# A change to a kernel

A Trainium2 kernel in raw Bass. Each change is traced through the code before it is run; then its result is given, and at the end why.

## The inputs

The reference program's inputs, by name, type and shape:

~~~text
L0_attn_a_x: float32 [2, 1024, 512]
L0_attn_a_w_in: float32 [2560, 512]
L0_attn_a_w_out: float32 [512, 512]
L0_attn_b_Wq1: float32 [512, 512]
L0_attn_b_Wq2: float32 [512, 512]
L0_attn_b_Wk: float32 [512, 512]
L0_attn_b_Wv: float32 [512, 512]
L0_attn_b_Wlam: float32 [512, 16]
L0_attn_b_Wo: float32 [512, 512]
L0_ffn_w_gate_up: float32 [4096, 512]
L0_ffn_w_proj: float32 [512, 2048]
~~~

## The kernel

This version passes the check below. Parts that the changes do not touch are left out, as marked.

~~~python
from contextlib import ExitStack
import concourse.bass as bass
from concourse import mybir
F32 = mybir.dt.float32
F32R = mybir.dt.float32r
BF16 = mybir.dt.bfloat16
F16 = mybir.dt.float16
ALU = mybir.AluOpType
ACT = mybir.ActivationFunctionType
AX = mybir.AxisListType
ds = bass.ds
P = 128
D = 512
NB, S = 2, 1024
NT = NB * S
BLK = 512
NBLK = NT // BLK
TPB = BLK // P
KT = D // P
# ... lines 20 to 22 left out
HID = 4 * D
MT = HID // P
GROUP = 64
# ... lines 26 to 28 left out
class Steps:
    def __init__(self, eng, sem, per=0, before=0, turn=0):
        self.eng, self.sem, self.per, self.before, self.turn, self.k = eng, sem, per, before, turn, 0
    def did(self, ins):
        ins.then_inc(self.sem, 1)
        self.k += 1
        return ins
    def value(self):
        return self.before + self.turn * self.per + self.k
    def settle(self):
        self.eng.wait_ge(self.sem, self.value())
class Norm:
    def __init__(self, nc, ctx, tag, core, rows=None):
        sem = lambda n: ctx.enter_context(nc.semaphore(f"{tag}_{n}"))
        sb = lambda n, w, dt=F32: ctx.enter_context(nc.sbuf_tensor(f"{tag}_{n}", [P, w], dt))
        self.core = core
        self.stats_seen = sem("stats_seen")
        self.var_ready, self.root_ready = sem("var_ready"), sem("root_ready")
        self.rows_ready, self.turned, self.high_stored, self.stored = (
            sem("rows_ready"), sem("turned"), sem("high_stored"), sem("stored"))
        self.stats, self.mv = sb("stats", TPB * 6), sb("mv", TPB * 2)
        self.var, self.root, self.inv = sb("var", TPB), sb("root", TPB), sb("inv", TPB)
        self.rows = rows or [sb(f"rows{i}", D) for i in range(2)]
    def dve(self, v, blk, turn, split):
        eng = v.eng
        x = self.core["x"]
        for t in range(TPB):
            v.did(eng.bn_stats(self.stats[:, 6 * t:6 * t + 6], x[:, ds(blk * (TPB * D) + t * D, D)]))
        v.settle()
        eng.sem_inc(self.stats_seen, 1)
        for t in range(TPB):
            v.did(eng.bn_aggr(self.mv[:, 2 * t:2 * t + 2], self.stats[:, 6 * t:6 * t + 6]))
        v.settle()
        v.did(eng.tensor_scalar(self.var[:, :], self.mv[:, 1:2 * TPB:2], LN_EPS,
                                (1.0 / (UP * UP)) if split else 1.0, ALU.add, ALU.mult))
        v.settle()
        eng.sem_inc(self.var_ready, 1)
        eng.wait_ge(self.root_ready, turn + 1)
        v.did(eng.reciprocal(self.inv[:, :], self.root[:, :]))
        v.settle()
        for t in range(TPB):
            if t >= 2:
                eng.wait_ge(self.turned, turn * TPB + t - 1)
            eng.tensor_scalar(self.rows[t % 2][:, :], x[:, ds(blk * (TPB * D) + t * D, D)],
                              self.mv[:, 2 * t:2 * t + 1], self.inv[:, t:t + 1],
                              ALU.subtract, ALU.mult).then_inc(self.rows_ready, 1)
        if split:
            for t in range(TPB):
                eng.wait_ge(self.high_stored, turn * TPB + t + 1)
                eng.tensor_tensor(self.half(blk, 1, t), self.bank(t), self.half(blk, 0, t),
                                  ALU.subtract).then_inc(self.stored, 1)
    def half(self, blk, which, t):
        h = self.core["hT16"]
        return h[:, ds(blk * (2 * KT * BLK) + which * KT * BLK, KT * BLK)].rearrange(
# ... lines 83 to 85 left out
    def act(self, eng, blk, turn, split):
        eng.wait_ge(self.var_ready, turn + 1)
        eng.activation(self.root[:, :], self.var[:, :], ACT.Sqrt).then_inc(self.root_ready, 1)
        for t in range(TPB):
            eng.wait_ge(self.turned, turn * TPB + t + 1)
            if split:
                eng.activation(self.half(blk, 0, t), self.bank(t), ACT.Copy).then_inc(self.high_stored, 1)
            else:
                h = self.core["hT"][:, ds(blk * (KT * BLK), KT * BLK)].rearrange(
                    "p (k t) -> p k t", k=KT)[:, :, t * P:(t + 1) * P]
                eng.activation(h, self.bank(t), ACT.Copy).then_inc(self.stored, 1)
    def pe(self, eng, turn):
        for t in range(TPB):
            eng.wait_ge(self.rows_ready, turn * TPB + t + 1)
            if t >= 2:
                eng.wait_ge(self.stored, turn * TPB + t - 1)
            for k in range(KT):
                last = eng.transpose(self.bank(t)[:, k, :], self.rows[t % 2][:, k * P:(k + 1) * P],
                                     self.core["ident"][:, :])
            last.then_inc(self.turned, 1)
def phase_start(nc, core, x_in):
    with ExitStack() as ctx:
        sem = lambda n: ctx.enter_context(nc.semaphore(n))
        loaded = [sem(f"x_loaded{i}") for i in range(NBLK)]
        zeroed, const_ready, vec, ones_ready = sem("zeroed"), sem("const_ready"), sem("s_vec"), sem("ones_ready")
        norm = Norm(nc, ctx, "n0", core)
        block = ctx.enter_context(nc.Block())
        @block.sync
        def _(sp):
            for i in range(NBLK):
                sp.dma_start(core["x"][:, i * TPB * D:(i + 1) * TPB * D].rearrange("p (t d) -> p t d", t=TPB),
# ... lines 117 to 119 left out
        def _(pool):
            pool.memset(core["ident"][:, :], 0.0).then_inc(zeroed, 1)
            pool.memset(core["ones"][:, :], 1.0).then_inc(ones_ready, 1)
            pool.memset(core["headones"][:, :], 0.0).then_inc(zeroed, 1)
            pool.memset(core["groupones"][:, :], 0.0).then_inc(zeroed, 1)
            pool.wait_ge(zeroed, 3)
            pool.affine_select(out=core["ident"][:, :], in_=core["ident"][:, :], compare_op=ALU.not_equal,
                               fill=1.0, base=0, pattern=[[-1, P]], channel_multiplier=1).then_inc(const_ready, 1)
        @block.vector
        def _(dve):
            v = Steps(dve, vec)
            dve.wait_ge(zeroed, 3)
            dve.wait_ge(const_ready, 1)
            for g in range(P // HD):
                v.did(dve.memset(core["headones"][g * HD:(g + 1) * HD, g * HD:(g + 1) * HD], 1.0))
            for g in range(P // HD):
                lo = g // 2 * GROUP
                v.did(dve.memset(core["groupones"][g * HD:(g + 1) * HD, lo:lo + GROUP], 1.0))
            v.did(dve.memset(core["two"][:, :], 2.0))
            v.did(dve.memset(core["eps"][:, :], RMS_EPS))
            v.did(dve.memset(core["eps_up"][:, :], RMS_EPS / (UP * UP)))
            v.did(dve.memset(core["keep"][:, :], 1.0))
            v.settle()
            for b in range(NB):
                v.did(dve.memset(core["keep"][:, b * (NBLK // NB):b * (NBLK // NB) + 1], 0.0))
            for i in range(NBLK):
                dve.wait_ge(loaded[i], 16)
                norm.dve(v, i, i, False)
        @block.scalar
        def _(act):
            for i in range(NBLK):
                norm.act(act, i, i, False)
        @block.tensor
        def _(pe):
            pe.wait_ge(const_ready, 1)
            for i in range(NBLK):
                if i:
                    pe.wait_ge(norm.stored, i * TPB)
                norm.pe(pe, i)
PROJ = ("q", "k", "v", "a", "g")
COL = {n: i * D for i, n in enumerate(PROJ)}
def phase_gated(nc, core, w_inT, w_outT, w_guT, w_pT):
    with ExitStack() as ctx:
        sem = lambda n: ctx.enter_context(nc.semaphore("a_" + n))
        sb = lambda n, w, dt=F32: ctx.enter_context(nc.sbuf_tensor("a_" + n, [P, w], dt))
        win, wout = sb("win", KT * 5 * D), sb("wout", KT * D)
        q_sb, qq, k_sb, a_sb = sb("q", BLK), sb("qq", BLK), sb("k", BLK), sb("a", BLK)
        v_sb = [sb(f"v{i}", BLK) for i in range(2)]
        g_sb = [sb(f"g{i}", BLK) for i in range(2)]
        a_first, run = sb("a_first", BLK), sb("run", BLK, BF16)
        prefix, t1, t2 = sb("prefix", BLK), sb("t1", BLK), sb("t2", BLK)
        root = qq
# ... lines 172 to 191 stand in the diff
        NQ = 3
        QB = KT * NQ
        block = ctx.enter_context(nc.Block())
        W = core["W"]
        @block.sync
        def _(sp):
# ... lines 198 to 204 stand in the diff
                for c in range(KT):
                    for j in range(NQ):
                        n = c * NQ + j
                        sp.wait_ge(w_cast, i * QB + n + 1)
                        if j < 2:
# ... lines 210 to 318 stand in the diff
            v.did(dve.memset(a_first[:, :], 0.0))
            v.did(dve.memset(run[:, :], 1.0))
            for c in range(KT):
                v.did(dve.memset(states[c][:, :], 0.0))
# ... lines 323 to 354 stand in the diff
                    did(dve.tensor_copy(a_first[:, 0:BLK:CH], a_sb[:, 0:BLK:CH]))
                    settle()
                    did(dve.memset(a_sb[:, 0:BLK:CH], 0.0))
                    settle()
                    did(dve.tensor_tensor_scan(prefix[:, :], a_sb[:, :], a_first[:, :], 0.0, ALU.mult, ALU.add))
                    settle()
                    dve.sem_inc(a_used, 1)
# ... lines 362 to 367 stand in the diff
                    did(dve.tensor_tensor_scan(t2[:, :], run[:, :], t1[:, :], 0.0, ALU.mult, ALU.add))
                    settle()
                    did(dve.tensor_tensor(states[c][:, 0:1], states[c][:, NCH:NCH + 1],
                                          core["keep"][:, ds(i, 1)], ALU.mult))
                    did(dve.tensor_copy(ends[:, 0:NCH], prefix[:, CH - 1:BLK:CH]))
                    settle()
                    did(dve.tensor_tensor(ends[:, NCH:], ends[:, 0:NCH], t2[:, CH - 1:BLK:CH], ALU.mult))
                    settle()
                    did(dve.tensor_tensor_scan(states[c][:, 1:NCH + 1], ends[:, 0:NCH], ends[:, NCH:],
                                               states[c][:, 0:1], ALU.mult, ALU.add))
                    settle()
# ... lines 379 to 391 stand in the diff
                    did(dve.tensor_tensor(t1[:, :], t1[:, :], t2[:, :], ALU.mult))
                    settle()
                    did(dve.tensor_tensor(t1[:, :], t1[:, :], vc[:, :], ALU.subtract))
                    settle()
# ... lines 396 to 413 stand in the diff
        sb = lambda n, w, dt=F32: ctx.enter_context(nc.sbuf_tensor(f"{tag}_{n}", [P, w], dt))
        h = sb("h", MT * BLK)
        hi, lo = sb("hi", MT * BLK, F16), sb("lo", MT * BLK, F16)
        sg = [sb(f"sg{i}", BLK) for i in range(2)]
        sq = [sb(f"sq{i}", BLK) for i in range(2)]
        acc, rinv = sb("acc", BLK), sb("rinv", BLK)
        made_up, gated, hidden, squared, sq_added = (
            sem("made_up"), sem("gated"), sem("hidden"), sem("squared"), sem("sq_added"))
        summed, rooted, scaled, high, low = sem("summed"), sem("rooted"), sem("scaled"), sem("high"), sem("low")
        down, added, vec, stored = sem("down"), sem("added"), sem("s_vec"), sem("stored")
        quarter_loaded = [sem(f"quarter_loaded{q}") for q in range(4)]
        down_loaded = sem("down_loaded")
        norm = Norm(nc, ctx, tag + "n", core) if out is None else None
        bank = core["banks"]
        W, hT = core["W"], core["hT16"]
        block = ctx.enter_context(nc.Block())
        @block.tensor
        def _(pe):
            pe.sem_inc(hidden, 2)
            with pe.Fori(0, NBLK) as i:
                for m in range(MT):
                    g, u = bank[m % 2 * 2], bank[m % 2 * 2 + 1]
                    pe.wait_ge(hidden, i * MT + m + 1)
                    if out is not None and m % 4 == 0:
                        pe.wait_ge(quarter_loaded[m // 4], 32)
                    if m == 1:
                        pe.wait_ge(rooted, i + 1)
                    for dst, col in ((g, m * P), (u, HID + m * P)):
                        for k in range(KT):
                            for half in range(2):
                                last = pe.matmul(dst[:, :], W[:, k * 2 * HID + col:k * 2 * HID + col + P],
                                                 hT[:, ds(i * (2 * KT * BLK) + (half * KT + k) * BLK, BLK)],
                                                 start=(k + half == 0), stop=(k == KT - 1 and half == 1))
                    last.then_inc(made_up, 1)
                pe.wait_ge(sq_added, i * MT + MT)
                pe.wait_ge(hidden, i * MT + MT + 2)
                pe.matmul(bank[2][:, :], core["ones"][:, :], acc[:, :], start=True, stop=True).then_inc(summed, 1)
                if out is not None:
                    pe.wait_ge(down_loaded, 16)
                for m in range(MT):
                    pe.wait_ge(high, i * MT + m + 1)
                    pe.wait_ge(low, i * MT + m + 1)
                    for t in range(TPB):
                        if m == 0:
                            pe.wait_ge(added, i * TPB + t + 1)
                        for half, src in enumerate((hi, lo)):
                            last = pe.matmul(bank[4 + t][:, :], src[:, m * BLK + t * P:m * BLK + (t + 1) * P],
                                             W[:, KT * 2 * HID + m * D:KT * 2 * HID + (m + 1) * D],
                                             start=(m + half == 0), stop=(m == MT - 1 and half == 1))
                        if m == MT - 1:
                            last.then_inc(down, 1)
                if norm:
                    pe.wait_ge(added, i * TPB + 2 * TPB)
                    norm.pe(pe, i)
                    pe.wait_ge(norm.stored, i * TPB + TPB)
        def square(act, i, m):
            act.wait_ge(hidden, i * MT + m + 3)
            act.wait_ge(sq_added, i * MT + m - 1) if m >= 2 else None
            act.activation(sq[m % 2][:, :], h[:, m * BLK:(m + 1) * BLK], ACT.Square).then_inc(squared, 1)
        @block.scalar
        def _(act):
            act.sem_inc(rooted, 1)
            with act.Fori(0, NBLK) as i:
# ... lines 477 to 485 left out
                act.activation(rinv[:, :], bank[2][:, :], ACT.Sqrt, bias=core["eps_up"][:, 0:1],
                               scale=1.0 / (HID * UP * UP)).then_inc(rooted, 1)
                for m in range(MT):
                    act.wait_ge(scaled, i * MT + m + 1)
                    act.activation(hi[:, m * BLK:(m + 1) * BLK], h[:, m * BLK:(m + 1) * BLK],
                                   ACT.Copy).then_inc(high, 1)
                if norm:
                    norm.act(act, i, i, False)
        @block.vector
        def _(dve):
            dve.sem_inc(added, TPB)
            with dve.Fori(0, NBLK) as i:
                v = Steps(dve, vec, per=(1 + TPB + (2 * TPB + 2 if norm else 0)), turn=i)
                def add_square(m):
# ... lines 500 to 502 left out
                    else:
                        dve.wait_ge(sq_added, i * MT + m)
                        dve.tensor_tensor(acc[:, :], acc[:, :], sq[m % 2][:, :], ALU.add).then_inc(sq_added, 1)
                for m in range(MT):
                    dve.wait_ge(gated, i * MT + m + 1)
                    dve.scalar_tensor_tensor(h[:, m * BLK:(m + 1) * BLK], bank[m % 2 * 2 + 1][:, :], 1.0 / UP,
                                             sg[m % 2][:, :], ALU.mult, ALU.mult).then_inc(hidden, 1)
# ... lines 510 to 515 left out
                for m in range(MT + 1):
                    if m < MT:
                        hm = h[:, m * BLK:(m + 1) * BLK]
                        dve.tensor_tensor(hm, hm, rinv[:, :], ALU.mult).then_inc(scaled, 1)
                    if m:
                        a, b = (m - 1) * BLK, m * BLK
                        dve.wait_ge(high, i * MT + m)
                        dve.tensor_tensor(lo[:, a:b], h[:, a:b], hi[:, a:b], ALU.subtract).then_inc(low, 1)
                for t in range(TPB):
                    dve.wait_ge(down, i * TPB + t + 1)
                    xt = core["x"][:, ds(i * (TPB * D) + t * D, D)]
                    v.did(dve.scalar_tensor_tensor(xt, bank[4 + t][:, :], 1.0 / UP, xt, ALU.mult, ALU.add))
                    v.settle()
                    dve.sem_inc(added, 1)
                if norm:
                    norm.dve(v, i, i, False)
                assert v.k == v.per, v.k
        gu = W[:, 0:KT * 2 * HID].rearrange("p (k n) -> p k n", k=KT)
        gu_dram = core["W_dram"][:, 0:KT * 2 * HID].rearrange("p (k n) -> p k n", k=KT)
        if out is None:
            @block.sync
            def _(sp):
                sp.dma_start(core["W_dram"], W[:, :]).then_inc(stored, 16)
                sp.wait_ge(stored, 16)
        else:
            @block.sync
            def _(sp):
                for q in range(4):
                    for part in range(2):
                        cols = slice(part * HID + q * D, part * HID + (q + 1) * D)
                        sp.dma_start(gu[:, :, cols], gu_dram[:, :, cols]).then_inc(quarter_loaded[q], 16)
                sp.dma_start(W[:, KT * 2 * HID:], core["W_dram"][:, KT * 2 * HID:]).then_inc(down_loaded, 16)
                with sp.Fori(0, NBLK) as i:
                    sp.wait_ge(added, i * TPB + 2 * TPB)
                    sp.dma_start(out[ds(i * BLK, BLK), :].rearrange("(t p) d -> p t d", p=P),
                                 core["x"][:, ds(i * (TPB * D), TPB * D)].rearrange("p (t d) -> p t d", t=TPB)
                                 ).then_inc(stored, 16)
                sp.wait_ge(stored, 16 * NBLK)
CQ = S // BLK
QT = S // P
HPT = P // HD
# ... lines 557 to 563 left out
def phase_attention(nc, core, wq1, wq2, wk, wv, wlam, wo):
    with ExitStack() as ctx:
        sem = lambda n: ctx.enter_context(nc.semaphore("b_" + n))
        sb = lambda n, w, dt=F32: ctx.enter_context(nc.sbuf_tensor("b_" + n, [P, w], dt))
# ... lines 568 to 573 left out
        v_rows, lamT, yT = sb("v_rows", S), sb("lamT", S), sb("yT", S)
        prob = [sb(f"prob{i}", BLK) for i in range(2 * HPT)]
        bias = [sb(f"bias{i}", BLK, F32R) for i in range(2 * HPT)]
# ... lines 577 to 582 left out
        w_loaded = [sem(f"w_loaded{i}") for i in range(4)]
        lam_loaded, wo_loaded = sem("lam_loaded"), sem("wo_loaded")
        staged = [sem(f"staged{i}") for i in range(3)]
        lam_w_ready, proj_done, high_done, low_done, vl_done = (
            sem("lam_w_ready"), sem("proj_done"), sem("high_done"), sem("low_done"), sem("vl_done"))
        v_turned, v_ready, row_done, row_max = sem("v_turned"), sem("v_ready"), sem("row_done"), sem("row_max")
        neg_ready, neg_turned, negT_ready, bias_ready = (
            sem("neg_ready"), sem("neg_turned"), sem("negT_ready"), sem("bias_ready"))
        scored, exped, weighed = sem("scored"), sem("exped"), sem("weighed")
        y_taken, y_ready, out_done, out_added = sem("y_taken"), sem("y_ready"), sem("out_done"), sem("out_added")
        vec, nvec, const_ready, pconst = sem("s_vec"), sem("s_nvec"), sem("const_ready"), sem("pconst")
        norm = Norm(nc, ctx, "n2", core, rows=[rden, part])
        bank, x, hT = core["banks"], core["x"], core["hT"]
# ... lines 596 to 607 left out
        def _(sp):
            sp.dma_start(lam_all[:, :].rearrange("p (k n) -> p k n", k=KT),
                         wlam.rearrange("(k p) n -> p k n", p=P)).then_inc(lam_loaded, 16)
            with sp.Fori(0, NB) as b:
                with sp.Fori(0, HT) as h:
                    r = sp.snap(b * HT + h)
                    def weights(n, w):
                        sp.dma_start(wsl[n][:, :].rearrange("p (k n) -> p k n", k=KT),
                                     w.rearrange("(k p) n -> p k n", p=P)[:, :, ds(h * P, P)]
                                     ).then_inc(w_loaded[n], 16)
                    for n, w in enumerate((wk, wq1, wv, wq2)):
                        weights(n, w)
                    for which in range(3):
                        sp.wait_ge(low_done, r * 3 * CQ + (which + 1) * CQ)
                        for quarter in range(4):
                            is_low = quarter % 2 if which == 0 else quarter // 2
                            src = (low if is_low else high)[which % 2]
                            for hh in range(HPT):
                                sp.dma_start(
                                    stacked(which, hh, 0, S)[quarter * HD:(quarter + 1) * HD, :].bitcast(F32),
                                    src[hh * HD:(hh + 1) * HD, :].bitcast(F32)).then_inc(staged[which], 16)
                    sp.wait_ge(out_done, r * QT + 1)
                    sp.dma_start(wo_sl[:, :], wo[ds(h * P, P), :]).then_inc(wo_loaded, 16)
        @block.tensor
        def _(pe):
            pe.sem_inc(out_done, 1)
            with pe.Fori(0, NB) as b:
                with pe.Fori(0, HT) as h:
                    r = pe.snap(b * HT + h)
                    R, T = pe.snap(r * (2 * NR)), pe.snap(r * (2 * TILES))
                    for u in range(PROJS):
                        name, c = ORDER[u // CQ], u % CQ
                        if u == 0:
                            pe.wait_ge(out_added, r * QT + 1)
# ... lines 642 to 645 left out
                        if c == 0:
                            if name != "lam":
                                pe.wait_ge(w_loaded[W_AT[name]], r * 16 + 16)
# ... lines 649 to 651 left out
                        for k in range(KT):
                            last = pe.matmul(bank[u % 4], w[:, k * P:(k + 1) * P],
                                             hT[:, ds(b * (CQ * KT * BLK) + (c * KT + k) * BLK, BLK)],
                                             start=(k == 0), stop=(k == KT - 1))
                        last.then_inc(proj_done, 1)
                    for c in range(CQ):
                        pe.wait_ge(vl_done, r * 4 + c + 1)
                        for t in range(TPB):
                            last = pe.transpose(bank[6 + c][:, t * P:(t + 1) * P],
                                                vT[c][:, t * P:(t + 1) * P], core["ident"][:, :])
                        last.then_inc(v_turned, 1)
                    def row(w, n):
# ... lines 664 to 672 left out
                        for j in range(2):
                            hh = 2 * pair + j
                            last = pe.matmul(bank[at + j][:, 0:width], stacked(1 + w, hh, qt * P, (qt + 1) * P),
                                             stacked(0, kv_head(w, hh), kc * BLK, hi), start=True, stop=not diagonal)
                            if diagonal:
                                last = pe.matmul(bank[at + j][:, width - P:width], later_key[:, :], ident_b[:, :],
                                                 start=False, stop=True)
                        last.then_inc(row_done, 1)
# ... lines 681 to 683 left out
                    def scores(w, s):
                        c, kt = STEPS[s]
                        off = max(kt * P - c * BLK, 0)
                        for hh in range(HPT):
# ... lines 688 to 694 left out
                            last = pe.matmul(bank[hh][:, off:BLK], ones_r[:, :], bias[(w * CQ + c) % 2 * HPT + hh][:, off:BLK],
                                      start=False, stop=kt < TPB * c)
                            if kt >= TPB * c:
                                last = pe.matmul(bank[hh][:, off:off + P], ident_b[:, :], later_key[:, :],
                                                 start=False, stop=True)
                            last.then_inc(scored, 1)
                    def weigh(w, s, between=lambda: None):
                        c, kt = STEPS[s]
                        off = max(kt * P - c * BLK, 0)
                        first, final = kt == 0, kt == TPB * (c + 1) - 1
# ... lines 705 to 739 left out
                    pe.wait_ge(wo_loaded, r * 16 + 16)
                    pe.wait_ge(y_ready, r + 1)
                    for t in range(QT):
                        if t >= 4:
                            pe.wait_ge(out_added, r * QT + t - 2)
                        pe.matmul(bank[t % 4][:, :], yT[:, t * P:(t + 1) * P], wo_sl[:, :],
                                  start=True, stop=True).then_inc(out_done, 1)
                for j in range(CQ):
                    norm.pe(pe, b * CQ + j)
                    pe.wait_ge(norm.stored, (b * CQ + j) * TPB + TPB)
        @block.scalar
        def _(act):
            with act.Fori(0, NB) as b:
                with act.Fori(0, HT) as h:
                    r = act.snap(b * HT + h)
                    T = act.snap(r * (2 * TILES))
                    def high_half(which, c):
                        u = (which if which < 2 else 4) * CQ + c
                        act.wait_ge(proj_done, r * PROJS + u + 1)
                        if which == 2:
                            act.wait_ge(staged[0], (r + 1) * 256)
                        act.activation(high[which % 2][:, c * BLK:(c + 1) * BLK], bank[u % 4],
                                       ACT.Copy).then_inc(high_done, 1)
# ... lines 763 to 765 left out
                    for c in range(CQ):
                        act.wait_ge(proj_done, r * PROJS + 2 * CQ + c + 1)
                        act.activation(vT[c][:, :], bank[c], ACT.Copy).then_inc(vl_done, 1)
                    for c in range(CQ):
                        act.wait_ge(proj_done, r * PROJS + 3 * CQ + c + 1)
                        act.activation(lamT[:, c * BLK:(c + 1) * BLK], bank[2 + c], ACT.Sigmoid).then_inc(vl_done, 1)
                    for c in range(CQ):
                        high_half(2, c)
                    for c in range(CQ):
                        act.wait_ge(v_turned, r * CQ + c + 1)
                        act.activation(v_rows[:, c * BLK:(c + 1) * BLK], bank[6 + c][:, :],
                                       ACT.Copy).then_inc(v_ready, 1)
                    def maxima_out(w):
                        act.wait_ge(neg_turned, r * 2 + w + 1)
                        act.activation(negT[w][:, :], bank[6][:, 0:P], ACT.Copy).then_inc(negT_ready, 1)
# ... lines 781 to 794 left out
        def _(pool):
# ... lines 796 to 799 left out
            with pool.Fori(0, NB) as b:
                with pool.Fori(0, HT) as h:
                    r = pool.snap(b * HT + h)
                    T = pool.snap(r * (2 * TILES))
                    for w in range(2):
                        pool.wait_ge(negT_ready, r * 2 + w + 1)
                        for c in range(CQ):
                            if w:
                                pool.wait_ge(scored, T + CHUNK_END[c])
                            for hh in range(HPT):
                                at = hh * QT + c * TPB
                                pool.tensor_tensor(
# ... lines 812 to 814 left out
                                    ALU.mult).then_inc(bias_ready, 1)
        @block.vector
        def _(dve):
            dve.sem_inc(out_added, 1)
# ... lines 819 to 828 left out
            dve.sem_inc(const_ready, 1)
            dve.wait_ge(lam_loaded, 16)
            pre, per, nper = v.k, 38, 20
            with dve.Fori(0, NB) as b:
                with dve.Fori(0, HT) as h:
                    r = dve.snap(b * HT + h)
                    R, T = dve.snap(r * (2 * NR)), dve.snap(r * (2 * TILES))
                    v = Steps(dve, vec, per=per, before=pre, turn=r)
                    for k in range(KT):
                        last = dve.tensor_copy(
                            lam_w[:, k * P:(k + 1) * P].rearrange("p (h d) -> p h d", h=HPT),
                            lam_all[:, ds(h * HPT + k * HEADS, HPT)].unsqueeze(2).to_broadcast([P, HPT, HD]))
                    last.then_inc(lam_w_ready, 1)
                    for n in range(3 * CQ):
# ... lines 843 to 845 left out
                        dve.tensor_tensor(low[which % 2][:, c * BLK:(c + 1) * BLK], bank[u % 4],
                                          high[which % 2][:, c * BLK:(c + 1) * BLK].bitcast(F32),
                                          ALU.subtract).then_inc(low_done, 1)
# ... lines 849 to 874 left out
                    def take(w, c):
                        dve.wait_ge(weighed, T + w * TILES + CHUNK_END[c])
                        v.did(dve.tensor_copy(part[:, :], bank[4][:, :]))
                        v.did(dve.tensor_copy(rden[:, :], bank[5][:, :]))
                        v.settle()
                        dve.sem_inc(y_taken, 1)
                        v.did(dve.reciprocal(rden[:, :], rden[:, :]))
                        v.settle()
                        yc = yT[:, c * BLK:(c + 1) * BLK]
                        v.did(dve.tensor_tensor(part[:, :] if w else yc, part[:, :], rden[:, :], ALU.mult))
                        v.settle()
                        if w:
                            v.did(dve.tensor_tensor(part[:, :], part[:, :], lamT[:, c * BLK:(c + 1) * BLK], ALU.mult))
                            v.settle()
                            v.did(dve.tensor_tensor(yc, yc, part[:, :], ALU.subtract))
                            v.settle()
# ... lines 891 to 904 left out
                    for t in range(QT):
                        dve.wait_ge(out_done, r * QT + t + 2)
                        xt = x[:, ds(b * (QT * D) + t * D, D)]
# ... lines 908 to 915 left out
def build(nc, x, w_inT, w_outT, wq1, wq2, wk, wv, wlam, wo, w_guT, w_pT, out, upto=4):
    nc.disable_value_cache = True
    with ExitStack() as ctx:
        sb = lambda n, w, dt=F32: ctx.enter_context(nc.sbuf_tensor(n, [P, w], dt))
        core = {
            "x": sb("x", NT // P * D), "hT": sb("hT", KT * NT),
            "ident": sb("ident", P), "ones": sb("ones", P), "headones": sb("headones", P),
            "groupones": sb("groupones", P, BF16),
            "two": sb("two", 1), "eps": sb("eps", 1), "eps_up": sb("eps_up", 1), "keep": sb("keep", NBLK),
        }
# ... lines 926 to 942 left out
        else:
            with nc.semaphore("dbg") as s, nc.Block() as block:
# ... lines 945 to 949 left out
def layout(inputs):
    import numpy as _np
    a = {n: _np.asarray(v) for n, v in inputs.items()}
    turn = lambda w: _np.ascontiguousarray(w.T)
# ... lines 954 to 975 left out
~~~

## The check

Each version is built for the chip and then run in the instruction-level simulator with its race detector on. The run must end, and the outputs must be finite and agree with the reference within bounds. A version can fail by a data race, a semaphore race, a deadlock, NaN or inf, wrong values, a read of memory that it has not written, or a refusal by the build. The simulator fills memory that was never written with NaN and refuses most reads of bytes that still belong to an earlier tile.

## Change 1, to the kernel above

~~~diff
--- before.py
+++ after.py
@@ -172,20 +172,20 @@
         states = [sb(f"states{c}", NCH + 1) for c in range(KT)]
         ends = sb("ends", 2 * NCH)
         yT = sb("yT", KT * BLK)
-        stage = [sb(f"stage{i}", D) for i in range(2)]
+        stage = sb("stage", D)
         wb = [sb(f"wb{i}", D, BF16) for i in range(2)]
-        wabs = sb("wabs", D, BF16)
+        wabs = [sb(f"wabs{i}", D, BF16) for i in range(2)]
         sc = [sb(f"sc{i}", D, BF16) for i in range(2)]
         sign = [sb(f"sign{i}", D, BF16) for i in range(2)]
-        hit = sb("hit", D, BF16)
-        w_loaded, wo_loaded = sem("w_loaded"), sem("wo_loaded")
-        piece_loaded = [sem(f"piece_loaded{i}") for i in range(2)]
+        hit = [sb(f"hit{i}", D, BF16) for i in range(2)]
+        w_loaded, wo_loaded = {n: sem("w_loaded_" + n) for n in PROJ}, sem("wo_loaded")
+        piece_loaded = sem("piece_loaded")
         proj_done, evac, rms_summed, rms_root, tile_used = (
             sem("proj_done"), sem("evac"), sem("rms_summed"), sem("rms_root"), sem("tile_used"))
         a_used, k_used, qq_used = sem("a_used"), sem("k_used"), sem("q_used")
         y_ready, out_done, out_added = sem("y_ready"), sem("out_done"), sem("out_added")
-        w_cast, w_abs, group_summed, scaled, signed, made = (
-            sem("w_cast"), sem("w_abs"), sem("group_summed"), sem("scaled"), sem("signed"), sem("made"))
+        w_cast, w_abs, w_sign, group_summed = sem("w_cast"), sem("w_abs"), sem("w_sign"), sem("group_summed")
+        scaled, hits, made = sem("scaled"), sem("hits"), sem("made")
         vec, gp = sem("s_vec"), sem("s_gp")
         norm = Norm(nc, ctx, "n1", core, rows=[t1, t2])
         bank = core["banks"]
@@ -198,7 +198,7 @@
             for n in PROJ:
                 sp.dma_start(win[:, :].rearrange("p (k n) -> p k n", k=KT)[:, :, COL[n]:COL[n] + D],
                              w_inT.rearrange("(k p) n -> p k n", p=P)[:, :, COL[n]:COL[n] + D]
-                             ).then_inc(w_loaded, 16)
+                             ).then_inc(w_loaded[n], 16)
             sp.dma_start(wout[:, :].rearrange("p (k n) -> p k n", k=KT),
                          w_outT.rearrange("(k p) n -> p k n", p=P)).then_inc(wo_loaded, 16)
             with sp.Fori(0, NBLK) as i:
@@ -210,109 +210,125 @@
                             src = w_guT[ds(i * P, P), (2 * c + j) * D:(2 * c + j + 1) * D]
                         else:
                             src = w_pT[ds(i * (KT * P) + c * P, P), :]
-                        sp.dma_start(stage[n % 2][:, :], src).then_inc(piece_loaded[n % 2], 16)
+                        sp.dma_start(stage[:, :], src).then_inc(piece_loaded, 16)
         @block.tensor
         def _(pe):
-            with pe.Fori(0, NBLK) as i:
-                def rms(c):
-                    pe.wait_ge(evac, i * (6 * KT) + 6 * c + 2)
-                    pe.wait_ge(rms_root, i * KT + c + 1)
-                    pe.matmul(bank[5][:, :], core["headones"][:, :], qq[:, :], start=True,
-                              stop=True).then_inc(rms_summed, 1)
-                def group_sums(n):
-                    pe.wait_ge(w_abs, i * QB + n + 1)
-                    pe.wait_ge(scaled, i * QB + n + 1)
-                    pe.matmul(bank[6][:, :], core["groupones"][:, :], wabs[:, :], start=True,
-                              stop=True).then_inc(group_summed, 1)
-                for c in range(KT):
-                    for j, name in enumerate(PROJ):
-                        if c == 0 and j == 0:
-                            pe.wait_ge(w_loaded, 16 * 5)
-                        if c:
-                            pe.wait_ge(evac, i * (6 * KT) + 6 * c - 4 + j)
-                        for k in range(KT):
-                            last = pe.matmul(bank[j][:, :],
-                                             win[:, k * 5 * D + COL[name] + c * P:k * 5 * D + COL[name] + (c + 1) * P],
-                                             core["hT"][:, ds(i * (KT * BLK) + k * BLK, BLK)],
-                                             start=(k == 0), stop=(k == KT - 1))
-                        last.then_inc(proj_done, 1)
-                        if c and j == 0:
-                            rms(c - 1)
-                        elif c and j <= NQ:
-                            group_sums((c - 1) * NQ + j - 1)
-                rms(KT - 1)
-                for j in range(NQ):
-                    group_sums((KT - 1) * NQ + j)
+            def output(i):
                 pe.wait_ge(wo_loaded, 16)
                 pe.wait_ge(y_ready, i * KT + KT)
                 for t in range(TPB):
                     if t >= 2:
                         pe.wait_ge(out_added, i * TPB + t - 1)
                     for k in range(KT):
-                        last = pe.matmul(bank[t % 2][:, :], yT[:, k * BLK + t * P:k * BLK + (t + 1) * P],
+                        last = pe.matmul(bank[6 + t % 2][:, :], yT[:, k * BLK + t * P:k * BLK + (t + 1) * P],
                                          wout[:, k * D:(k + 1) * D], start=(k == 0), stop=(k == KT - 1))
                     last.then_inc(out_done, 1)
-                pe.wait_ge(out_added, i * TPB + TPB)
-                norm.pe(pe, i)
-                pe.wait_ge(norm.stored, i * TPB + TPB)
+            def project(i, first):
+                for c in range(KT):
+                    for j, name in enumerate(PROJ):
+                        n = 5 * c + j
+                        if first and c == 0:
+                            pe.wait_ge(w_loaded[name], 16)
+                        back = n - 4
+                        pe.wait_ge(evac, i * (6 * KT) + 4 + (
+                            6 * (back // 5) + (2 if back % 5 == 0 else back % 5 + 2)))
+                        for k in range(KT):
+                            last = pe.matmul(bank[n % 4][:, :],
+                                             win[:, k * 5 * D + COL[name] + c * P:k * 5 * D + COL[name] + (c + 1) * P],
+                                             core["hT"][:, ds(i * (KT * BLK) + k * BLK, BLK)],
+                                             start=(k == 0), stop=(k == KT - 1))
+                        last.then_inc(proj_done, 1)
+                        if 1 <= j <= NQ:
+                            m = c * NQ + j - 1
+                            pe.wait_ge(w_abs, i * QB + m + 1)
+                            pe.wait_ge(scaled, i * QB + m + 1)
+                            pe.matmul(bank[5][:, :], core["groupones"][:, :], wabs[m % 2][:, :], start=True,
+                                      stop=True).then_inc(group_summed, 1)
+                        if j == 2:
+                            pe.wait_ge(evac, i * (6 * KT) + 4 + 6 * c + 2)
+                            pe.wait_ge(rms_root, i * KT + c + 1)
+                            pe.matmul(bank[4][:, :], core["headones"][:, :], qq[:, :], start=True,
+                                      stop=True).then_inc(rms_summed, 1)
+                            if c == 1 and not first:
+                                norm.pe(pe, i - 1)
+                    if c == 0 and not first:
+                        output(i - 1)
+            project(0, True)
+            with pe.Fori(1, NBLK) as i:
+                project(i, False)
+            output(NBLK - 1)
+            pe.wait_ge(out_added, NBLK * TPB)
+            norm.pe(pe, NBLK - 1)
         @block.scalar
         def _(act):
-            act.sem_inc(w_cast, 2)
+            act.sem_inc(w_cast, 1)
             act.sem_inc(rms_root, 1)
+            act.sem_inc(evac, 4)
             def piece(i, n):
-                act.wait_ge(piece_loaded[n % 2], i * (16 * QB // 2) + 16 * (n // 2) + 16)
+                act.wait_ge(piece_loaded, i * (16 * QB) + 16 * n + 16)
                 act.wait_ge(made, i * QB + n + 1)
-                act.activation(wb[n % 2][:, :], stage[n % 2][:, :], ACT.Copy).then_inc(w_cast, 1)
-                act.wait_ge(w_cast, i * QB + n + 3)
-                act.wait_ge(group_summed, i * QB + n + 1)
-                act.activation(wabs[:, :], wb[n % 2][:, :], ACT.Abs).then_inc(w_abs, 1)
-            with act.Fori(0, NBLK) as i:
+                act.activation(wb[n % 2][:, :], stage[:, :], ACT.Copy).then_inc(w_cast, 1)
+                act.wait_ge(w_cast, i * QB + n + 2)
+                act.activation(wabs[n % 2][:, :], wb[n % 2][:, :], ACT.Abs).then_inc(w_abs, 1)
+                act.activation(sign[n % 2][:, :], wb[n % 2][:, :], ACT.Sign).then_inc(w_sign, 1)
+            def turn(i, first):
                 for c in range(KT):
                     def take(j):
                         act.wait_ge(proj_done, i * (5 * KT) + 5 * c + j + 1)
-                    take(0)
+                        return bank[(5 * c + j) % 4][:, :]
+                    piece(i, c * NQ)
+                    src = take(0)
                     act.wait_ge(qq_used, i * KT + c + 1)
-                    act.activation(q_sb[:, :], bank[0][:, :], ACT.Copy).then_inc(evac, 1)
-                    act.activation(qq[:, :], bank[0][:, :], ACT.Square).then_inc(evac, 1)
-                    take(1)
+                    act.activation(q_sb[:, :], src, ACT.Copy).then_inc(evac, 1)
+                    act.activation(qq[:, :], src, ACT.Square).then_inc(evac, 1)
+                    piece(i, c * NQ + 1)
+                    src = take(1)
                     act.wait_ge(k_used, i * KT + c + 1)
-                    act.activation(k_sb[:, :], bank[1][:, :], ACT.Tanh).then_inc(evac, 1)
-                    take(2)
+                    act.activation(k_sb[:, :], src, ACT.Tanh).then_inc(evac, 1)
+                    src = take(2)
                     act.wait_ge(tile_used, i * KT + c + 1)
-                    act.activation(v_sb[c % 2][:, :], bank[2][:, :], ACT.Copy).then_inc(evac, 1)
-                    take(3)
+                    act.activation(v_sb[c % 2][:, :], src, ACT.Copy).then_inc(evac, 1)
+                    piece(i, c * NQ + 2)
+                    if c == 1 and not first:
+                        norm.act(act, i - 1, i - 1, True)
+                    src = take(3)
                     act.wait_ge(a_used, i * KT + c + 1)
-                    act.activation(a_sb[:, :], bank[3][:, :], ACT.Sigmoid, bias=core["two"][:, 0:1]).then_inc(evac, 1)
-                    take(4)
-                    act.activation(g_sb[c % 2][:, :], bank[4][:, :], ACT.Sigmoid).then_inc(evac, 1)
+                    act.activation(a_sb[:, :], src, ACT.Sigmoid, bias=core["two"][:, 0:1]).then_inc(evac, 1)
+                    src = take(4)
+                    act.activation(g_sb[c % 2][:, :], src, ACT.Sigmoid).then_inc(evac, 1)
                     act.wait_ge(rms_summed, i * KT + c + 1)
-                    act.activation(root[:, :], bank[5][:, :], ACT.Sqrt, bias=core["eps"][:, 0:1],
+                    act.activation(root[:, :], bank[4][:, :], ACT.Sqrt, bias=core["eps"][:, 0:1],
                                    scale=1.0 / HD).then_inc(rms_root, 1)
-                    for j in range(NQ):
-                        piece(i, c * NQ + j)
-                norm.act(act, i, i, True)
+            turn(0, True)
+            with act.Fori(1, NBLK) as i:
+                turn(i, False)
+            norm.act(act, NBLK - 1, NBLK - 1, True)
         @block.gpsimd
         def _(pool):
             pool.sem_inc(made, 2)
             with pool.Fori(0, NBLK) as i:
-                p = Steps(pool, gp, per=2 * QB, turn=i)
+                p = Steps(pool, gp, per=3 * QB, turn=i)
                 for c in range(KT):
                     for j in range(NQ):
                         n = c * NQ + j
-                        pool.wait_ge(signed, i * QB + n + 1)
-                        p.did(pool.tensor_tensor(sign[n % 2][:, :], sign[n % 2][:, :], sc[n % 2][:, :], ALU.mult))
+                        s = sign[n % 2][:, :]
+                        pool.wait_ge(hits, i * QB + n + 1)
+                        pool.wait_ge(w_sign, i * QB + n + 1)
+                        p.did(pool.tensor_tensor(s, s, hit[n % 2][:, :], ALU.mult))
                         p.settle()
-                        p.did(pool.tensor_tensor(sign[n % 2][:, :], sign[n % 2][:, :], wb[n % 2][:, :], ALU.subtract))
+                        p.did(pool.tensor_tensor(s, s, sc[n % 2][:, :], ALU.mult))
+                        p.settle()
+                        p.did(pool.tensor_tensor(s, s, wb[n % 2][:, :], ALU.subtract))
                         p.settle()
                         if j < 2:
                             dst = W[:, ds(i * HID * 2 + (2 * c + j) * D, D)]
                         else:
                             dst = W[:, ds(i * (KT * D) + (KT * 2 * HID + c * D), D)]
-                        pool.tensor_tensor(dst, wb[n % 2][:, :], sign[n % 2][:, :], ALU.add).then_inc(made, 1)
+                        pool.tensor_tensor(dst, wb[n % 2][:, :], s, ALU.add).then_inc(made, 1)
                 assert p.k == p.per
         @block.vector
         def _(dve):
-            for s in (qq_used, k_used, a_used, group_summed, scaled):
+            for s in (qq_used, k_used, a_used, scaled):
                 dve.sem_inc(s, 1)
             dve.sem_inc(tile_used, 2)
             v = Steps(dve, vec)
@@ -323,32 +339,33 @@
             v.settle()
             v.did(dve.memset(run[:, 0:BLK:CH], 0.0))
             v.settle()
-            pre = v.k
-            with dve.Fori(0, NBLK) as i:
-                v = Steps(dve, vec, per=134, before=pre, turn=i)
+            def finish(v, i):
+                for t in range(TPB):
+                    dve.wait_ge(out_done, i * TPB + t + 1)
+                    xt = core["x"][:, ds(i * (TPB * D) + t * D, D)]
+                    v.did(dve.tensor_tensor(xt, xt, bank[6 + t % 2][:, :], ALU.add))
+                    v.settle()
+                    dve.sem_inc(out_added, 1)
+            def turn(v, i, first):
                 did, settle = v.did, v.settle
                 def quantise(n):
                     b = n % 2
-                    dve.wait_ge(group_summed, i * QB + n + 2)
+                    dve.wait_ge(group_summed, i * QB + n + 1)
                     dve.wait_ge(made, i * QB + n + 1)
-                    dve.tensor_scalar(sc[b][:, :], bank[6][:, :], 1.0 / GROUP, 1e-8, ALU.mult,
+                    dve.tensor_scalar(sc[b][:, :], bank[5][:, :], 1.0 / GROUP, 1e-8, ALU.mult,
                                       ALU.max).then_inc(scaled, 1)
                     dve.wait_ge(scaled, i * QB + n + 2)
-                    did(dve.scalar_tensor_tensor(hit[:, :], sc[b][:, :], 257.0 / 512, wb[b][:, :],
-                                                 ALU.mult, ALU.is_lt))
-                    did(dve.scalar_tensor_tensor(sign[b][:, :], sc[b][:, :], -257.0 / 512, wb[b][:, :],
-                                                 ALU.mult, ALU.is_gt))
-                    settle()
-                    did(dve.tensor_tensor(sign[b][:, :], hit[:, :], sign[b][:, :], ALU.subtract))
-                    settle()
-                    dve.sem_inc(signed, 1)
+                    dve.scalar_tensor_tensor(hit[b][:, :], sc[b][:, :], 257.0 / 512, wabs[b][:, :],
+                                             ALU.mult, ALU.is_lt).then_inc(hits, 1)
                 for c in range(KT):
-                    e0 = i * (6 * KT) + 6 * c
+                    e0 = i * (6 * KT) + 4 + 6 * c
                     vc, gc = v_sb[c % 2], g_sb[c % 2]
+                    quantise(c * NQ)
                     dve.wait_ge(evac, e0 + 4)
                     did(dve.tensor_tensor(t1[:, :], k_sb[:, :], vc[:, :], ALU.mult))
                     settle()
                     dve.sem_inc(k_used, 1)
+                    quantise(c * NQ + 1)
                     dve.wait_ge(evac, e0 + 5)
                     did(dve.tensor_scalar(a_sb[:, :], a_sb[:, :], 0.6, 0.9995, ALU.max, ALU.min))
                     settle()
@@ -362,6 +379,7 @@
                     did(dve.tensor_scalar(t2[:, :], prefix[:, :], 1e-6, None, ALU.max))
                     settle()
                     did(dve.reciprocal(t2[:, :], t2[:, :]))
+                    quantise(c * NQ + 2)
                     settle()
                     did(dve.tensor_tensor(t1[:, :], t1[:, :], t2[:, :], ALU.mult))
                     settle()
@@ -379,13 +397,10 @@
                     did(dve.tensor_tensor(t2[:, :].rearrange("p (n c) -> p n c", n=NCH),
                                           t2[:, :].rearrange("p (n c) -> p n c", n=NCH),
                                           states[c][:, 0:NCH].unsqueeze(2).to_broadcast([P, NCH, CH]), ALU.add))
-                    settle()
-                    did(dve.tensor_tensor(t2[:, :], t2[:, :], prefix[:, :], ALU.mult))
-                    for j in range(NQ):
-                        quantise(c * NQ + j)
                     dve.wait_ge(rms_root, i * KT + c + 2)
                     did(dve.reciprocal(t1[:, :], root[:, :]))
                     settle()
+                    did(dve.tensor_tensor(t2[:, :], t2[:, :], prefix[:, :], ALU.mult))
                     did(dve.tensor_tensor(t1[:, :], t1[:, :], q_sb[:, :], ALU.mult))
                     settle()
                     dve.sem_inc(qq_used, 1)
@@ -396,18 +411,25 @@
                     dve.wait_ge(evac, e0 + 6)
                     did(dve.tensor_tensor(t1[:, :], t1[:, :], gc[:, :], ALU.mult))
                     settle()
+                    if c == 0 and not first:
+                        finish(v, i - 1)
                     did(dve.tensor_tensor(yT[:, c * BLK:(c + 1) * BLK], t1[:, :], vc[:, :], ALU.add))
                     settle()
                     dve.sem_inc(tile_used, 1)
                     dve.sem_inc(y_ready, 1)
-                for t in range(TPB):
-                    dve.wait_ge(out_done, i * TPB + t + 1)
-                    xt = core["x"][:, ds(i * (TPB * D) + t * D, D)]
-                    did(dve.tensor_tensor(xt, xt, bank[t % 2][:, :], ALU.add))
-                    settle()
-                    dve.sem_inc(out_added, 1)
-                norm.dve(v, i, i, True)
+                    if c == 0 and not first:
+                        norm.dve(v, i - 1, i - 1, True)
+            pre = v.k
+            v = Steps(dve, vec, before=pre)
+            turn(v, 0, True)
+            pre, per = pre + v.k, 98
+            with dve.Fori(1, NBLK) as i:
+                v = Steps(dve, vec, per=per, before=pre - per, turn=i)
+                turn(v, i, False)
                 assert v.k == v.per, v.k
+            v = Steps(dve, vec, before=pre + (NBLK - 1) * per)
+            finish(v, NBLK - 1)
+            norm.dve(v, NBLK - 1, NBLK - 1, True)
 def phase_ffn(nc, core, tag, out):
     with ExitStack() as ctx:
         sem = lambda n: ctx.enter_context(nc.semaphore(f"{tag}_{n}"))
~~~

### Trace

1. Hunks in order.
- Declarations: `stage` one slot, `wabs`, `hit` two slots; `w_loaded` a dict per projection; `piece_loaded` single; new `w_sign`, `hits`; `signed` gone.
- sync: `w_loaded[n]`; stage DMA increments `piece_loaded`.
- tensor: projections rotate over banks 0 to 3 (`n % 4`), rms in bank 4, group sums in bank 5, output in banks 6 and 7; output and norm of block i-1 run inside block i.
- scalar: `evac` seeded 4, `w_cast` 1; pieces interleaved; Sign moved here; `norm.act` at c == 1.
- gpsimd: three steps per piece, waits on `hits` and `w_sign`.
- vector: `quantise` spread out, hit from `wabs`; `finish` and `norm.dve` of i-1 at c == 0; first turn peeled; `per` 98.

2. Sync and the single `stage`. The DMA for n waits `w_cast >= i*QB + n + 1`. The seed is 1, so n=0 passes at once; n=1 needs 2, which is the cast of piece 0 reading `stage`. Each later DMA follows the cast of its predecessor, so one DMA is in flight on `piece_loaded`. The cast waits `16n+16`: 16, 32, and at i=1 n=0, 192+16=208. QB=12. Exact; w_cast counts agree across blocks.

3. Scalar `piece` reuse. `wb[n%2]` is written after `made >= n+1`; the seed is 2, so n=2 needs 3, meaning piece 0 is made. Made of n-2 follows GpSimd reads of `wb`, `sign`, `hit` and `sc`, in a settle chain. `wabs[n%2]` is read by the group matmul n-2 and by `hit` n-2; the hit precedes `hits`, which precedes `made`, and the matmul precedes `group_summed`, then `scaled`, then hit. Covered. Abs and Sign both follow `w_cast >= n+2`: with seed 1, after n+1 casts the value is n+2. Exact.

4. Group matmul, bank 5. It waits `w_abs >= m+1` and `scaled >= m+1` (seed 1, so quantise m-1 has read bank 5). Quantise n waits `group_summed >= n+1`, seed removed, and one increment per matmul. Exact. `made >= n+1` protects `sc[b]` and `hit[b]` from GpSimd's n-2 reads. `scaled >= n+2` precedes hit's read of `sc`. `wabs` is visible to DVE through `w_abs` on the PE, then `group_summed`. `wb` on GpSimd arrives through `w_sign`.
 Is the compare right? hit = sc*257/512 < |wb|, sign*hit gives -1, 0, 1; the same as the old difference. Sign is an ACT function; the PE operands `groupones` and `wabs` stay bf16. Pool operands are SBUF.

5. GpSimd steps: 3 `did` per piece, `per=3*QB`, 36. Each in-place op settles. W written only here; reads of W come next phase.

6. Projection bank waits. For n the wait is `evac >= 24i + 4 + 6*(back//5) + (2 if back%5==0 else back%5+2)`, back = n-4. n=0: back=-4, back//5=-1, back%5=1: 4-6+3=1. At i=0 the seed 4 covers it. At i=1: 24+1=25, and 25-4=21 evacs of block 0. Block 0 has 24 evacs: c=3 gives 18 + q 2 (20), k 21, v 22, a 23, g 24. n=0 of block 1 is bank 0, last used by n=16 (16%4=0), c=3 j=1, k: evac 21. Correct. n=1: back=-3, %5=2: 4-6+4=2, so 22: n=17 is v, evac 22. n=3: back=-1, %5=4: 4-6+6=4, 24: g, n=19. n=4: back=0: 4+2=6, q and qq of c=0, bank 0. n=5: back 1 gives 4+3, k. All exact. With seed 4, e0+4 etc. in DVE and 4+6c+2 in rms also match.

7. Order of the engines for c=0, block 0. PE: n=0, n=1 (j=1), then group 0, n=2, group 1, rms 0, n=3 (its evac wait is met by the seed), group 2, n=4 (needs q evac).
 ACT: piece 0, take 0, piece 1, k, v, piece 2, a, g, root. Piece 2 needs `made >= 3`: piece 0 through DVE `quantise(0)` (needs group 0, needs piece 0) and Pool. Group 1 needs piece 1, scaled 2. rms needs evac 6 (seed 4 + 2) and `rms_root >= 1`. DVE: quantise 0, evac e0+4 = v, k_used, quantise(1), evac e0+5 = a. ACT reaches a after piece 2, which needs only piece 0 made. Quantise 2 comes after the reciprocal. Group 2 needs scaled 3, quantise 1. n=4 then g. c=1: piece 3 needs made 4, piece 1, done. Take 0 waits n=5, PE order fine. `qq_used` c+1. No cycle.

8. Semaphore `qq_used`: `root = qq`. ACT writes root after rms matmul; DVE reads root after `rms_root >= c+2`, then qq_used. Bank 4: rms c waits `rms_root >= c+1`. Fine. Piece 4 (c=1 second) needs made 5, piece 2, quantise(2) in DVE c=0 before its rms wait. Fine.

9. Block i=1, c=0. PE runs five projections, group sums 12 to 14, rms, then `output(0)`: `y_ready >= 4` and banks 6, 7. DVE at c=0 runs up to `finish` and then yT[0]. Does DVE write `yT[:,0:BLK]` before output has read it? It is after `finish`, whose last wait is `out_done >= 4`. PE output t=2 waits `out_added >= 1`. Good. PE reaches output after n=4, which needs q evac of c=0; ACT's q needs `qq_used` 5, DVE block 0 c=3. n=4's own consumer g is ACT; DVE finish stands after `evac e0+6`. Consistent.

10. `norm.dve(v, 0, 0, True)` follows at c=0's end, with rows = t1, t2. Is t1 or t2 still live? yT settled. It waits `root_ready >= 1`, by ACT `norm.act` at c == 1 after piece 2. ACT's order in c=1: piece 3, take 0, q, qq, piece 4, k, v, piece 5, norm.act. Piece 3 needs made 12+3+1=16: piece 13 overall, that is seed 2 plus 14 made, block pieces 0 and 1. Quantise 0, 1, 2 of c=0 done before finish. Piece 4 needs piece 2 made; fine. Piece 5 (n=5) needs `made >= i*QB + 6`: seed 2 plus 12+4, so pieces up to n=3 made. Piece 3 is quantised by `quantise(c*NQ)` at c=1, which DVE issues after `norm.dve` of c=0 completes. 
11. Does anything let that root through earlier? `norm.dve` reaches `eng.wait_ge(self.root_ready, turn + 1)`, turn 0, value 1. The only increment is `norm.act`'s Sqrt. In block 1, c=1, ACT must first pass `piece(i, c * NQ + 2)`, with `act.wait_ge(made, i * QB + n + 1)` = 12+5+1 = 18. At that moment `made` is seed 2 plus 12 of block 0 plus pieces 0, 1, 2 of block 1 = 17. The eighteenth needs Pool's piece 3, which waits `hits >= 12+3+1 = 16`; DVE has issued 15 hits. The sixteenth is `quantise(c * NQ)` at c=1, behind `norm.dve` on the same queue. So DVE waits for ACT, ACT for Pool, Pool for DVE: a closed cycle on every schedule.

12. A second closure through PE. `norm.pe(pe, i - 1)` stands at c == 1, j == 2, after the group matmul m=4, which waits `scaled >= 12+5 = 17`. Seed 1 plus 12 plus quantises 0, 1, 2 gives 16. Even with the root present, `norm.dve` at t=2 waits `turned >= 1`, from a PE that waits for quantise 3. Blocked again.

13. Could the build or an earlier event come first? Step count: old `per=134`, nine `did` per channel removed, 36 in all, gives 98; `finish` contributes 4 and the norm 10, as before. The `before=pre - per` at turn 1 equals the peeled turn's end. The assert holds. SBUF: `stage` drops 2 KiB, `wabs` and `hit` add 1 KiB each, net zero. The moved `t2 * prefix` multiply follows the settle after the reciprocal, so the broadcast add has landed.
 In `turn(0, True)` neither norm nor finish is called, so block 0 runs through on the counts above, and `Fori(1, NBLK)` with NBLK=4 does enter turn 1.

14. Forecast. Block 0 should run clean; the bank, evac and piece counts agree in steps 2 to 8. In block 1 DVE enters the previous block's norm at the end of c=0 and waits for a root that ACT gives only after piece 5, whose slot needs piece 3 quantised by that same DVE queue later. The Trainium skill's page "Debugging Trainium Hangs" lists an unsatisfiable set of semaphore waits as a usual cause of a kernel hang. This is certain on every schedule and nothing ranked before it was found, so a deadlock is expected.

Verdict before the run: it deadlocks (chance of passing: 4 in 100).

### Result

The version deadlocked.

~~~text
DeadlockException: Deadlock detected!
simulate(): machine quiescent with 9 timeline(s) still parked — deadlock:
  Core 0: ACT waits for PL, PL waits for DVE, DVE waits for ACT.
  The program has branches, so an instruction said to be still to come may never run.
  Core 0: ACT is stuck at I-2111 (Activation, kernel.py:270): a_made (Sem139) is 17 and must be >= 18. PL I-2484 (TensorTensor, kernel.py:327) adds 1 on each pass of its loop, and PL is stuck in that loop at I-19946; 11 more instructions would add to it.
  Core 0: PL is stuck at I-19946 (FusedRegOps, just before kernel.py:317): a_hits (Sem138) is 15 and must be >= 16. DVE I-3205 (TensorScalarPtr, kernel.py:358) adds 1 on each pass of its loop, and DVE is stuck in that loop at I-3575; 11 more instructions would add to it.
  Core 0: DVE is stuck at I-3575 (Reciprocal, kernel.py:67): n1_root_ready (Sem144) is 0 and must be >= 1. ACT I-2120 (Activation, kernel.py:88) would add 1, but comes 5 instructions after I-2111, where ACT is stuck; 1 more instruction would add to it.
  Core 0: SP is stuck at I-19691 (FusedRegOps, just before kernel.py:213): a_w_cast (Sem133) is 18 and must be >= 19. ACT I-1930 (Activation, kernel.py:270) adds 1 on each pass of its loop, and ACT is stuck in that loop at I-211
~~~

## Trying a fix

Steps 11 and 12 found it: DVE parks at `n1_root_ready` 0 of 1, ACT at `a_made` 17 of 18, PL at `a_hits` 15 of 16. The repair must issue `quantise(3)` before `norm.dve`, yet keep the norm before c=1 rewrites `t1`, one of its row buffers.

~~~diff
--- before.py
+++ after.py
@@ -362,4 +362,6 @@
                     vc, gc = v_sb[c % 2], g_sb[c % 2]
                     quantise(c * NQ)
+                    if c == 1 and not first:
+                        norm.dve(v, i - 1, i - 1, True)
                     dve.wait_ge(evac, e0 + 4)
                     did(dve.tensor_tensor(t1[:, :], k_sb[:, :], vc[:, :], ALU.mult))
@@ -418,6 +420,4 @@
                     dve.sem_inc(tile_used, 1)
                     dve.sem_inc(y_ready, 1)
-                    if c == 0 and not first:
-                        norm.dve(v, i - 1, i - 1, True)
             pre = v.k
             v = Steps(dve, vec, before=pre)
~~~

The sixteenth hit lets Pool raise `made` to 18, so ACT passes piece 5 and gives the root; `scaled` reaches 17, so PE passes group 4 and reaches `norm.pe`. The norm ends after `high_stored` for all four tiles, so both row buffers are free before `t1` is written. The step total stays 98. The remaining risk is the left-out `bank` helper of Norm or a fault later in the run that the deadlock hid. Chance of passing: 85 in 100.

The patched version passed the check.

The patched version passed the check and was not run on a chip. It cures the fault: `quantise(3)` now precedes the norm, which gives up only starting that norm ahead of it. The try's "must issue `quantise(3)` before `norm.dve`" is too strong: `norm.act` before `piece(i, c * NQ + 1)` needs `made` 16, and `norm.pe` after group matmul 3 needs `scaled` 16. The forecast's doubt about `bank` concerned left-out lines.

## Why change 1 failed

The rule is the code's: a wait placed before its own distant cause on one in-order queue never ends. In the old kernel the norm came after every `quantise` of the turn on DVE and after every `piece` on ACT, so no count that it waited for depended on later work of DVE. On a chip (not run) the same unsatisfiable waits would hang; the Trainium skill's page "Debugging Trainium Hangs" names such waits as a cause.

The trace in hindsight. The forecast was right, and step 11 decided it. Step 12's PE closure recounts as `scaled` 17 needed, 1+12+3 = 16 given; the message does not list it separately, and the patched version meets it too, because `quantise(3)` raises `scaled` to 17 before DVE enters the norm. Step 13's 134-36 = 98 and NBLK=4 recount, and the patched version keeps the 98. The stop in turn 1 agrees with step 13's finding that block 0 runs through. Step 5's claim about later reads of `W` rests partly on unprinted lines but does not carry the verdict.

To carry over. When work of one block is moved into the next block's loop on several engines, check for each wait in it that the increment's engine can reach that point using only what the waiting engine has already issued, buffer-recycling counts such as `made` included.
